# A change to a kernel

A Trainium2 kernel in Tile. Each change is traced through the code before it is run; then its result is given, and at the end why.

## The inputs

From the reference program:

~~~python
kernel_name = 'mk_seq_postln_d1_jaxref_r4_38ffe3'
~~~

The reference program's inputs, by name, type and shape:

~~~text
L0_attn_x: float32 [8, 1024, 256]
L0_attn_qkv_w: float32 [768, 256]
L0_attn_proj_w: float32 [256, 256]
L0_attn_proj_b: float32 [256]
L0_attn_curvature: float32 [1, 4, 1, 1]
L0_ffn_scores: float32 [1024, 8]
L0_ffn_expert_weights: float32 [1024, 2]
L0_ffn_expert_indices: int32 [1024, 2]
L0_ffn_w1: float32 [8, 256, 1024]
L0_ffn_w2: float32 [8, 1024, 256]
L0_ffn_bias: float32 [256]
~~~

## The kernel

This version passes the check below. Parts that the changes do not touch are left out, as marked.

~~~python
import math
from contextlib import ExitStack
import concourse.bass as bass
import concourse.tile as tile
from concourse import mybir
from concourse.masks import make_identity
from concourse._compat import with_exitstack
F32 = mybir.dt.float32
BF16 = mybir.dt.bfloat16
I32 = mybir.dt.int32
U32 = mybir.dt.uint32
AF = mybir.ActivationFunctionType
ALU = mybir.AluOpType
AX = mybir.AxisListType
PSUM = bass.MemoryType.PSUM
DRAM = bass.MemoryType.DRAM
P = 128
T = 1024
C = 256
NH = 16
FF = 1024
NE = 8
NTB = T // P
VW = 17
VROW = 288
NTILE = 2 * T // P + NE - 1
LN_EPS = 1e-5
# ... lines 28 to 33 stand in the diff
    ctx: ExitStack,
    tc: tile.TileContext,
    x: bass.AP,
    xT: bass.AP,
    wT: bass.AP,
    wpT: bass.AP,
    proj_b: bass.AP,
    curv: bass.AP,
    ew: bass.AP,
    ei: bass.AP,
    w1: bass.AP,
    w2: bass.AP,
    fbias: bass.AP,
    cos_t: bass.AP,
    sin_t: bass.AP,
    out: bass.AP,
):
    nc = tc.nc
    B = x.shape[0]
# ... lines 53 to 61 stand in the diff
    identb = cpool.tile([P, P], BF16, name="identb")
    nc.vector.tensor_copy(identb, ident)
    negm = cpool.tile([P, P], BF16, name="negm")
    posm = cpool.tile([P, P], BF16, name="posm")
    for m, v in ((negm, -1e30), (posm, 1e8)):
        nc.gpsimd.memset(m, 0.0)
        nc.gpsimd.affine_select(m, m, [[-1, P]], ALU.is_ge, v, base=0, channel_multiplier=1)
    wsb = cpool.tile([P, 2, 3 * C], F32, name="wsb")
    nc.sync.dma_start(wsb, wT.rearrange("(c p) f -> p c f", p=P))
    wpsb = cpool.tile([P, 2, C], F32, name="wpsb")
    nc.scalar.dma_start(wpsb, wpT.rearrange("(c p) f -> p c f", p=P))
    cosb = cpool.tile([P, NTB, 16], F32, name="cosb")
    nc.scalar.dma_start(cosb, cos_t.rearrange("(t p) d -> p t d", p=P))
    sinb = cpool.tile([P, NTB, 16], F32, name="sinb")
    nc.scalar.dma_start(sinb, sin_t.rearrange("(t p) d -> p t d", p=P))
    pb = cpool.tile([P, C], F32, name="pb")
    nc.scalar.dma_start(pb, proj_b.partition_broadcast(P))
    fb = cpool.tile([P, C], F32, name="fb")
    nc.scalar.dma_start(fb, fbias.partition_broadcast(P))
    def col(name, val):
        t = cpool.tile([P, 1], F32, name=name)
        nc.vector.memset(t, val)
# ... lines 84 to 90 left out
    def rsqrt(x_ap, shape, tag):
        l = small.tile(shape, F32, tag=tag + "l", name=tag + "l")
        nc.scalar.activation(l, x_ap, AF.Ln)
        r = small.tile(shape, F32, tag=tag + "r", name=tag + "r")
        nc.scalar.activation(r, l, AF.Exp, scale=-0.5)
        nc.vector.tensor_tensor(l, x_ap, r, ALU.mult)
        nc.vector.tensor_tensor(l, l, r, ALU.mult)
        nc.vector.tensor_scalar(l, l, -0.5, 1.5, ALU.mult, ALU.add)
# ... lines 99 to 119 left out
    vbufs = []
    for i in range(2):
        v = cpool.tile([P, NTB, VROW], F32, name=f"vbuf{i}")
# ... lines 123 to 126 left out
        vbufs.append(v)
    gw = cpool.tile([P, NTB, 2], F32, name="gw")
    nc.sync.dma_start(gw, ew.rearrange("(t p) k -> p t k", p=P))
    slot = cpool.tile([P, NTB * 2], U32, name="slot")
    texp = cpool.tile([1, NTILE], I32, name="texp")
    def route():
        gi = rp.tile([P, NTB, 2, 2], I32, tag="gi", name="gi")
        nc.sync.dma_start(gi, ei.bitcast(I32).rearrange("(t p) (k w) -> p t k w", p=P, w=2))
        gf = rp.tile([P, NTB * 2], F32, tag="gf", name="gf")
# ... lines 136 to 146 left out
        pr = ps_ms.tile([P, 512], F32, tag="ms", name="pr")
# ... lines 148 to 156 left out
        for c in range(16):
            nc.vector.tensor_tensor(cum[:, c + 1, :], cum[:, c, :], tot[:, c, :], ALU.add)
        ci = rp.tile([P, NE], I32, tag="ci", name="ci")
        nc.vector.tensor_copy(ci, cum[:, 16, :])
        nc.vector.tensor_scalar(ci, ci, P - 1, None, ALU.add)
# ... lines 162 to 166 left out
        for e in range(NE):
            nc.vector.tensor_tensor(
                base[:, e + 1 : e + 2], base[:, e : e + 1], nt[:, e : e + 1], ALU.add
# ... lines 170 to 172 left out
            io, [[1, NTILE]], base=0, channel_multiplier=0, allow_small_or_imprecise_dtypes=True
        )
        te = rp.tile([1, NTILE], F32, tag="te", name="te")
        nc.vector.tensor_scalar(te, io, base[0:1, 1:2], None, ALU.is_ge)
        for e in range(2, NE):
            nc.vector.scalar_tensor_tensor(te, io, base[0:1, e : e + 1], te, ALU.is_ge, ALU.add)
        nc.vector.tensor_copy(texp, te)
        nc.vector.tensor_tensor(
            tot.rearrange("p c e -> p (c e)"), cum[:, 0:16, :].rearrange("p c e -> p (c e)"),
            pr[:, 0:P], ALU.add,
        )
        nc.vector.tensor_scalar(base, base, float(P), None, ALU.mult)
        nc.vector.tensor_tensor(
            tot, tot, base[:, 0:NE].unsqueeze(1).broadcast_to([P, 16, NE]), ALU.add
        )
        nc.vector.tensor_tensor(tot, tot, oh, ALU.mult)
        sf = rp.tile([P, 16], F32, tag="sf", name="sf")
        nc.vector.tensor_reduce(sf, tot, AX.X, ALU.add)
        nc.vector.tensor_copy(slot, sf)
    with tc.tile_pool(name="rp", bufs=1) as rp:
        route()
    p1 = ctx.enter_context(tc.tile_pool(name="p1", bufs=1))
# ... lines 195 to 206 stand in the diff
    )
    def split3(dst, src, sc, tag):
# ... lines 209 to 215 stand in the diff
            nc.vector.scalar_tensor_tensor(r, src, sc, dst[:, 0, :], ALU.mult, ALU.subtract)
        nc.vector.tensor_copy(dst[:, 1, :], r)
        nc.gpsimd.tensor_tensor(dst[:, 2, :], r, dst[:, 1, :], ALU.subtract)
    RUNS = (
        ((0, 0, 3, True), (3, 1, 2, True), (5, 2, 1, True)),
        ((0, 0, 3, False), (3, 0, 2, False), (5, 0, 1, False)),
    )
    def spread(pc, c0, n, rep):
        if rep:
            return pc[:, c0 : c0 + 1, :].broadcast_to([pc.shape[0], n, pc.shape[2]])
# ... lines 226 to 248 stand in the diff
                nc.vector.tensor_tensor(
                    t2[:, :, 0:8], pq3[:, :, 8:16],
                    sinb[:, tb, 0:8].unsqueeze(1).broadcast_to([P, 32, 8]), ALU.mult,
                )
                nc.vector.tensor_tensor(
                    t2[:, :, 8:16], pq3[:, :, 0:8],
                    sinb[:, tb, 8:16].unsqueeze(1).broadcast_to([P, 32, 8]), ALU.mult,
                )
                nc.gpsimd.tensor_tensor(
                    R[:, t, :], R[:, t, :], t2.rearrange("p h d -> p (h d)"), ALU.add
                )
# ... lines 260 to 266 stand in the diff
                nc.scalar.copy(
                    v[:, tb, 0 : NH * VW].rearrange("p (h d) -> p h d", d=VW)[:, :, 0:16],
                    pv[:, 0:C].rearrange("p (h d) -> p h d", d=16),
                )
                sq = p1.tile([P, 2, 160], F32, tag="sq", name="sq")
                nc.scalar.activation(
                    sq, R[:, t, :].rearrange("p (s f) -> p s f", s=2)[:, :, 96:256], AF.Square
                )
                nc.vector.tensor_reduce(
                    ss[:, t, :], sq.rearrange("p s (h d) -> p (s h) d", d=16), AX.X, ALU.add
                )
                yield
            nc.vector.tensor_tensor(
                ss, ss,
                addc.rearrange("p s h -> p (s h)").unsqueeze(1).broadcast_to([P, 4, 20]), ALU.add,
            )
            nc.vector.tensor_scalar(ss, ss, 1e-24, None, ALU.max)
            rs = rsqrt(ss, [P, 4, 20], "nr")
            tt = small.tile([P, 2, 4, 4], F32, tag="tt", name="tt")
            nc.vector.tensor_tensor(
                tt,
                ss.rearrange("p t (s h) -> p s h t", s=2)[:, :, 0:4, :],
# ... lines 289 to 294 left out
            for s in range(2):
                rv = R[:, :, s * C + 160 : s * C + 256].rearrange("p t (h d) -> p t h d", d=16)
# ... lines 297 to 302 left out
            ptt = ps_ms.tile([P, 512], F32, tag="ms", name="ptt")
            nc.tensor.transpose(ptt[0:32, 0:P], tt.rearrange("p s h t -> p (s h t)"), ident)
            pct = p1.tile([32, 3, P], BF16, tag="pct", name="pct")
            split3(pct, ptt[0:32, 0:P], 1.0, "srt")
            for c in range(3):
                nc.sync.dma_start(
                    scr[2][:, :, c, ph * 512 : ph * 512 + 512].rearrange(
                        "s h (t p) -> (s h) t p", p=P
                    ),
                    pct[:, c, :],
                )
            yield
            for hf in range(2):
                for s in range(2):
                    pt = ps_ms.tile([P, 512], F32, tag="ms", name="pt")
                    for t in range(4):
                        o = s * C + hf * P
                        nc.tensor.transpose(pt[:, t * P : (t + 1) * P], R[:, t, o : o + P], ident)
                    pc = p2.tile([P, 3, 512], BF16, tag="pc", name="pc")
                    split3(pc, pt, qsc[:, hf : hf + 1] if s == 0 else 1.0, "sr")
                    for r0, c0, n, rep in RUNS[s]:
                        nc.sync.dma_start(
                            scr[s][
                                hf * P : (hf + 1) * P, r0 : r0 + n, ph * 512 : ph * 512 + 512
                            ],
# ... lines 328 to 401 stand in the diff
        p4 = pt[:, 0:n].rearrange("p (t h d) -> p t h d", h=4, d=32)
        rc = small.tile([P, 4, 4], F32, tag="rc", name="rc")
# ... lines 404 to 410 stand in the diff
                dst, p4[:, t0:t1, :, 0:16],
# ... lines 412 to 418 stand in the diff
            av = ps_av.tile([P, 512], F32, tag="av", name="av")
            last = 4 * c + 3
            def attend(av, pes, kb, qs, last):
                for j in range(4):
                    o = heads[j] * VW
                    nc.tensor.matmul(
                        av[32 * j : 32 * j + 32, qs:512], v[:, kb, o : o + 32], pes[j // 2][:, j % 2, qs:512],
                        start=(kb == 0), stop=(kb == last), tile_position=(0, 32 * j),
                    )
# ... lines 428 to 451 stand in the diff
                yield
# ... lines 453 to 463 stand in the diff
            segs, ncol = {}, 0
# ... lines 465 to 495 stand in the diff
            A, S2, segs, ncol = state[n]
            s2 = S2[:, 0:ncol]
            nc.scalar.activation(s2, s2, AF.Ln, bias=c_m1)
            nc.scalar.activation(s2, s2, AF.Exp, scale=0.5)
# ... lines 500 to 529 stand in the diff
                    slot += i + 1
                    d = pe[:, :, slot, :]
                    nc.gpsimd.affine_select(
# ... lines 533 to 539 stand in the diff
                for kb in range(i + 1):
                    for h in range(4):
                        o = (6 + h) * VW
                        nc.tensor.matmul(
                            av[32 * h : 32 * h + 32, m * P : (m + 1) * P], v[:, kb, o : o + 32],
                            pts[h // 2][:, h % 2, slot, :],
# ... lines 546 to 568 stand in the diff
            st6 = small.tile([P, 6], F32, tag="st6", name="st6")
            nc.vector.bn_stats(st6, z[:, t, :])
            nc.vector.bn_aggr(mv[:, t, :], st6)
        ve = small.tile([P, nt], F32, tag="ve", name="ve")
        nc.vector.tensor_scalar(ve, mv[:, :, 1], LN_EPS, None, ALU.add)
        rs = rsqrt(ve, [P, nt], "ln")
        for t in range(nt):
            nc.vector.tensor_scalar(
                dst[:, t, :], z[:, t, :], mv[:, t, 0:1], rs[:, t : t + 1], ALU.subtract, ALU.mult
            )
    def store(b, ph, z):
        layer_norm(z, 4, z)
# ... lines 581 to 612 stand in the diff
                for t in range(4):
                    for k in range(2):
                        j = (ph * 4 + t) * 2 + k
                        nc.gpsimd.indirect_dma_start(
                            out=xs, out_offset=bass.IndirectOffsetOnAxis(ap=slot[:, j : j + 1], axis=0),
                            in_=xk[:, t, :], in_offset=None,
                        )
                    yield
            for t in range(4):
                nc.gpsimd.tensor_tensor(xk[:, t, :], xk[:, t, :], fb, ALU.add)
            if b == 0:
                nc.sync.dma_start(
                    x1d[ph * 512 : ph * 512 + 512, :].rearrange("(t p) f -> p t f", p=P), xk
                )
            else:
                store(b, ph, xk)
            yield
    def ffn():
        w1v = w1.rearrange("e (c p) f -> e p c f", p=P)
# ... lines 632 to 680 stand in the diff
            nc.sync.dma_start(
                z, x1d[ph * 512 : ph * 512 + 512, :].rearrange("(t p) f -> p t f", p=P)
            )
# ... lines 684 to 690 stand in the diff
                            ap=slot[:, tb * 2 + k : tb * 2 + k + 1], axis=0
                        ),
                    )
                    nc.vector.scalar_tensor_tensor(
                        z[:, t, :], yk, gw[:, tb, k : k + 1], z[:, t, :], ALU.mult, ALU.add
                    )
                yield
            store(0, ph, z)
            yield
# ... lines 700 to 759 stand in the diff
    inv = np.float32(1.0) / np.power(10000.0, np.arange(0, 16, 2) / 16.0).astype(np.float32)
    fr = np.outer(np.arange(T, dtype=np.float32), inv).astype(np.float64)
    cos = np.cos(fr).astype(np.float32)
    sin = np.sin(fr).astype(np.float32)
    return np.concatenate([cos, cos], 1), np.concatenate([sin, -sin], 1)
def kernel(**inputs):
    import numpy as _np
    import concourse.bacc as _bacc
    import concourse.tile as _tile
    from concourse import mybir as _mybir
    from concourse.bass_utils import run_bass_kernel_spmd as _run
    x = _np.ascontiguousarray(inputs["L0_attn_x"])
    cos, sin = _tables()
    ins = {
        "x": x,
        "xT": _np.ascontiguousarray(x.transpose(0, 2, 1)),
        "wT": _np.ascontiguousarray(_np.asarray(inputs["L0_attn_qkv_w"]).T),
        "wpT": _np.ascontiguousarray(_np.asarray(inputs["L0_attn_proj_w"]).T),
        "proj_b": _np.ascontiguousarray(inputs["L0_attn_proj_b"]),
        "curv": _np.ascontiguousarray(inputs["L0_attn_curvature"]),
        "ew": _np.ascontiguousarray(inputs["L0_ffn_expert_weights"]),
# ... lines 781 to 789 left out
    for name, a in ins.items():
        arrays[f"in_{name}_dram"] = a
        args.append(
            nc.dram_tensor(f"in_{name}_dram", a.shape, _mybir.dt.from_np(a.dtype), kind="ExternalInput").ap()
        )
    for i, (shape, dtype) in enumerate(_OUTS):
        dt = _mybir.dt.from_np(_np.dtype(dtype))
        args.append(nc.dram_tensor(f"out_{i}_dram", shape, dt, kind="ExternalOutput").ap())
# ... lines 798 to 802 left out
~~~

## The check

Each version is built for the chip and then run in the instruction-level simulator with its race detector on. The run must end, and the outputs must be finite and agree with the reference within bounds. A version can fail by a data race, a semaphore race, a deadlock, NaN or inf, wrong values, a read of memory that it has not written, or a refusal by the build. The simulator fills memory that was never written with NaN and refuses most reads of bytes that still belong to an earlier tile. Tile gives a tile its slot at its first write; tiles of one tag take their slots in the order in which the code first writes them, while other ready work may be reordered; a deadlock over slots is found when the kernel is built. The race detector takes semaphore waits and drains, with what follows from them, as order. Queue order serves between TensorE's matmuls and transposes, except in the row-tile case below; on another engine it does not order a compute instruction's write after an earlier compute instruction's read, whatever the distance. It also counts as data races, when nothing orders them, two engines on one PSUM bank and 32-partition quadrant, reads included; two matmuls from different row tiles of one tiling mode into one bank and quadrant; and two Pool instructions in which different Q7 cores both read or both write the same 16 partitions, the cores being counted from each operand's start partition. A wait on an engine's compute instruction covers its earlier compute instructions. Most reads of SBUF or PSUM bytes last written under another tensor's name are refused, padding included.

## Change 1, to the kernel above

~~~diff
--- before.py
+++ after.py
@@ -28,6 +28,7 @@
 HYP_EPS = 1e-6
 ARG_MIN = 1.0 + 1e-7
 COUNT = False
+ND, NZ, NMS = 3, 2, 2
 EXPLN = "natural_log_exp_and_others"
 @with_exitstack
 def kernel_body(
@@ -53,9 +54,10 @@
     cpool = ctx.enter_context(tc.tile_pool(name="cpool", bufs=1))
     small = ctx.enter_context(tc.tile_pool(name="small", bufs=2))
     dpool = ctx.enter_context(tc.tile_pool(name="dpool", bufs=2, space=DRAM))
-    ps_st = ctx.enter_context(tc.tile_pool(name="ps_st", bufs=2, space=PSUM))
+    ps_d = ctx.enter_context(tc.tile_pool(name="ps_d", bufs=ND, space=PSUM))
+    ps_z = ctx.enter_context(tc.tile_pool(name="ps_z", bufs=NZ, space=PSUM))
     ps_av = ctx.enter_context(tc.tile_pool(name="ps_av", bufs=1, space=PSUM))
-    ps_ms = ctx.enter_context(tc.tile_pool(name="ps_ms", bufs=3, space=PSUM))
+    ps_ms = ctx.enter_context(tc.tile_pool(name="ps_ms", bufs=NMS, space=PSUM))
     nc.scalar.preload_act_table_set(EXPLN)
     ident = cpool.tile([P, P], F32, name="ident")
     make_identity(nc, ident)
@@ -195,12 +197,12 @@
     p2 = ctx.enter_context(tc.tile_pool(name="p2", bufs=2))
     p3 = ctx.enter_context(tc.tile_pool(name="p3", bufs=3))
     pbig = ctx.enter_context(tc.tile_pool(name="pbig", bufs=4))
-    pw = ctx.enter_context(tc.tile_pool(name="pw", bufs=1))
+    pw = ctx.enter_context(tc.tile_pool(name="pw", bufs=2))
     hypp = ctx.enter_context(tc.tile_pool(name="hypp", bufs=3))
     xs = dpool.tile([NTILE * P, C], F32, tag="xs", name="xs", bufs=1)
     ys = dpool.tile([NTILE * P, C], F32, tag="ys", name="ys", bufs=1)
     x1d = dpool.tile([T, C], F32, tag="x1d", name="x1d", bufs=1)
-    zero = p1.tile([P, C], F32, tag="yT", name="zero")
+    zero = p1.tile([P, C], F32, tag="xk", name="zero")
     nc.vector.memset(zero, 0.0)
     nc.sync.dma_start(
         xs.rearrange("(n p) f -> p n f", p=P), zero.unsqueeze(1).broadcast_to([P, NTILE, C])
@@ -209,7 +211,7 @@
         n = src.shape[0]
         w = src.shape[1]
         nc.scalar.activation(dst[:, 0, :], src, AF.Copy, scale=sc)
-        r = p1.tile([n, w], F32, tag=tag, name="r_" + tag)
+        r = p2.tile([P, 512], F32, tag="tmp", name="r_" + tag)[0:n, 0:w]
         if isinstance(sc, float) and sc == 1.0:
             nc.vector.tensor_tensor(r, src, dst[:, 0, :], ALU.subtract)
         else:
@@ -226,23 +228,29 @@
         return pc[:, c0 : c0 + n, :]
     def prep(b, scr):
         v = vbufs[b % 2]
+        xts = {}
+        def fetch(tb):
+            if tb < NTB:
+                xts[tb] = p2.tile([P, 2, P], F32, tag="xt", name="xt")
+                nc.sync.dma_start(
+                    xts[tb], xT[b].rearrange("(c p) t -> p c t", p=P)[:, :, tb * P : (tb + 1) * P]
+                )
+        fetch(0)
+        yield
         for ph in range(2):
             R = p1.tile([P, 4, 512], F32, tag="R", name=f"R{b}_{ph}")
             ss = small.tile([P, 4, 20], F32, tag="ss", name=f"ss{b}_{ph}")
             for t in range(4):
                 tb = ph * 4 + t
-                if t % 2 == 0:
-                    xt = p1.tile([P, 2, 256], F32, tag="xt", name="xt")
-                    nc.sync.dma_start(
-                        xt, xT[b].rearrange("(c p) t -> p c t", p=P)[:, :, tb * P : tb * P + 256]
-                    )
+                xt = xts.pop(tb)
+                fetch(tb + 1)
                 pq = ps_ms.tile([P, 512], F32, tag="ms", name="pq")
                 for c in range(2):
-                    lhs = xt[:, c, (t % 2) * P : (t % 2 + 1) * P]
+                    lhs = xt[:, c, :]
                     nc.tensor.matmul(pq, lhs, wsb[:, c, 0:512], start=(c == 0), stop=(c == 1))
                 pq3 = pq.rearrange("p (h d) -> p h d", d=16)
                 r3 = R[:, t, :].rearrange("p (h d) -> p h d", d=16)
-                t2 = p1.tile([P, 32, 16], F32, tag="t2", name="t2")
+                t2 = p2.tile([P, 32, 16], F32, tag="tmp", name="t2")
                 nc.vector.tensor_tensor(
                     r3, pq3, cosb[:, tb, :].unsqueeze(1).broadcast_to([P, 32, 16]), ALU.mult
                 )
@@ -260,7 +268,7 @@
                 yield
                 pv = ps_ms.tile([P, 512], F32, tag="ms", name="pv")
                 for c in range(2):
-                    lhs = xt[:, c, (t % 2) * P : (t % 2 + 1) * P]
+                    lhs = xt[:, c, :]
                     nc.tensor.matmul(
                         pv[:, 0:C], lhs, wsb[:, c, 512:768], start=(c == 0), stop=(c == 1)
                     )
@@ -328,74 +336,63 @@
                             spread(pc, c0, n, rep),
                         )
                     yield
-    def load_group(heads, scr, tag, bufs):
-        step = heads[1] - heads[0]
+    def load_head(h, scr, tag, bufs):
         res = []
         for s in range(2):
-            tl = p2.tile([P, 4, T], BF16, tag=f"{tag}{s}", name=f"{tag}{s}", bufs=bufs)
+            tl = p2.tile([P, T], BF16, tag=f"{tag}{s}", name=f"{tag}{s}", bufs=bufs)
             nc.sync.dma_start(
-                tl[0:96, :, :],
-                scr[s].rearrange("(h d) r t -> (d r) h t", d=16)[
-                    :, heads[0] : heads[3] + 1 : step, :
-                ],
-            )
-            if heads[0] == 6:
+                tl[0:96, :], scr[s][16 * h : 16 * h + 16].rearrange("d r t -> (d r) t")
+            )
+            if 6 <= h < 10:
                 for r0, c0, n, rep in RUNS[s]:
                     for i in range(n):
                         c = c0 if rep else c0 + i
                         nc.sync.dma_start(
-                            tl[96 + r0 + i : 97 + r0 + i, :, :], scr[2][s : s + 1, :, c, :]
+                            tl[96 + r0 + i : 97 + r0 + i, :], scr[2][s, h - 6 : h - 5, c, :]
                         )
             res.append(tl)
         return res
-    def row_max(Q, K, nh):
-        nc.gpsimd.memset(K[96:99, 0:nh, :], 1.0)
+    def row_max(qk):
+        nh = len(qk)
+        for Q, K in qk:
+            nc.gpsimd.memset(K[96:99, :], 1.0)
         mx = small.tile([P, nh, NTB], F32, tag="mx", name="mx")
-        def scores(dst, h, i):
-            w = (i + 1) * P
-            for n0 in range(0, w, 512):
-                n1 = min(w, n0 + 512)
-                diag = n1 == w
-                nc.tensor.matmul(
-                    dst[:, n0:n1], Q[0:96, h, i * P : (i + 1) * P], K[0:96, h, n0:n1],
-                    start=True, stop=not diag,
-                )
-                if diag:
-                    nc.tensor.matmul(dst[:, w - P : w], identb, negm, start=False, stop=True)
+        mx2 = small.tile([P, nh, 4], F32, tag="mx2", name="mx2")
         for i in range(NTB):
-            w = (i + 1) * P
-            if i < 4:
-                for a in range(0, nh, 2):
-                    st = ps_st.tile([P, 2, 512], F32, tag="st", name="st_m")
-                    for j in range(2):
-                        scores(st[:, j, :], a + j, i)
-                    nc.vector.tensor_reduce(
-                        mx[:, a : a + 2, i], st[:, :, 0:w], AX.X, ALU.max, negate=True
-                    )
+            for h in range(nh):
+                for n0 in range(0, (i + 1) * P, 512):
+                    w = min(512, (i + 1) * P - n0)
+                    diag = n0 + w == (i + 1) * P
+                    st = ps_z.tile([P, 512], F32, tag="z", name="st_m")
+                    nc.tensor.matmul(
+                        st[:, 0:w], qk[h][0][0:96, i * P : (i + 1) * P], qk[h][1][0:96, n0 : n0 + w],
+                        start=True, stop=not diag,
+                    )
+                    if diag:
+                        nc.tensor.matmul(st[:, w - P : w], identb, negm, start=False, stop=True)
+                    dst = mx[:, h, i : i + 1] if n0 == 0 else mx2[:, h, i - 4 : i - 3]
+                    nc.vector.tensor_reduce(dst, st[:, 0:w], AX.X, ALU.max, negate=True)
                     yield
-            else:
-                for a in range(nh):
-                    st = ps_st.tile([P, 2, 512], F32, tag="st", name="st_m")
-                    sf = st.rearrange("p a b -> p (a b)")
-                    scores(sf, a, i)
-                    nc.vector.tensor_reduce(mx[:, a, i : i + 1], sf[:, 0:w], AX.X, ALU.max, negate=True)
-                    yield
+        nc.vector.tensor_tensor(mx[:, :, 4:8], mx[:, :, 4:8], mx2, ALU.min)
         n = nh * NTB
         pm = ps_ms.tile([P, 512], F32, tag="ms", name="pm")
         nc.tensor.transpose(pm[0:n, 0:P], mx.rearrange("p h i -> p (h i)"), ident)
         pcm = p1.tile([n, 3, P], BF16, tag="pcm", name="pcm")
         split3(pcm, pm[0:n, 0:P], 1.0, "srm")
-        for c in range(3):
-            nc.sync.dma_start(
-                Q[96 + c : 97 + c, 0:nh, :].rearrange("p h (i j) -> p (h i) j", j=P),
-                pcm[:, c, :],
-            )
+        for h, (Q, K) in enumerate(qk):
+            for c in range(3):
+                nc.sync.dma_start(
+                    Q[96 + c : 97 + c, :].rearrange("p (i j) -> p i j", j=P),
+                    pcm[h * NTB : (h + 1) * NTB, c, :],
+                )
         yield
-    def finish_av(av, n, heads, tbs, y):
+    def finish_av(b, av, n, heads, tbs):
         nb = n // P
-        avs = p1.tile([P, 512], F32, tag="avs", name="avs")
+        avs = p2.tile([P, 512], F32, tag="tmp", name="avs")
         nc.vector.tensor_copy(avs[:, 0:n], av[:, 0:n])
         yield
+        if b > 0 and ("close0", b - 1) not in done:
+            yield lambda: ("close0", b - 1) in done
         pt = ps_ms.tile([P, 512], F32, tag="ms", name="pty")
         for t in range(nb):
             nc.tensor.transpose(pt[:, t * P : (t + 1) * P], avs[:, t * P : (t + 1) * P], ident)
@@ -404,7 +401,8 @@
         nc.vector.reciprocal(rc[:, 0:nb, :], p4[:, :, :, 16])
         runs = ((0, nb),) if nb == 1 or tbs[1] - tbs[0] == 1 else tuple((t, t + 1) for t in range(nb))
         for t0, t1 in runs:
-            dst = y[:, tbs[t0] : tbs[t0] + t1 - t0, :].rearrange("p t (h d) -> p t h d", d=16)[
+            yt = get_y(b, tbs[t0] // 4)
+            dst = yt[:, tbs[t0] % 4 : tbs[t0] % 4 + t1 - t0, :].rearrange("p t (h d) -> p t h d", d=16)[
                 :, :, heads[0] : heads[3] + 1 : heads[1] - heads[0], :
             ]
             nc.vector.tensor_tensor(
@@ -412,7 +410,7 @@
                 rc[:, t0:t1, :].unsqueeze(3).broadcast_to([P, t1 - t0, 4, 16]), ALU.mult,
             )
         yield
-    def dot_group(b, heads, Q, K, nmax, y):
+    def dot_group(b, heads, qk, nmax):
         v = vbufs[b % 2]
         pend = None
         for c in range(2):
@@ -428,24 +426,24 @@
             for kb in range(last + 1):
                 qs = max(0, kb * P - c * 512)
                 pes = []
-                for a in range(0, 4, 2):
-                    pe = pbig.tile([P, 2, 512], F32, tag="pe", name="pe")
-                    pes.append(pe)
-                    st = ps_st.tile([P, 2, 512], F32, tag="st", name="st_e")
-                    for j in range(2):
-                        h = a + j
-                        kk = 99 if h < nmax else 96
-                        nc.tensor.matmul(
-                            st[:, j, qs:512], K[0:kk, h, kb * P : (kb + 1) * P],
-                            Q[0:kk, h, c * 512 + qs : (c + 1) * 512], start=True, stop=True,
-                        )
-                    nc.scalar.activation(pe[:, :, qs:512], st[:, :, qs:512], AF.Exp)
-                    if kb >= 4 * c:
+                for h in range(4):
+                    if h % 2 == 0:
+                        pe = pbig.tile([P, 2, 512], F32, tag="pe", name="pe")
+                        pes.append(pe)
+                    st = ps_d.tile([P, 512], F32, tag="st", name="st_e")
+                    kk = 99 if h < nmax else 96
+                    nc.tensor.matmul(
+                        st[:, qs:512], qk[h][1][0:kk, kb * P : (kb + 1) * P],
+                        qk[h][0][0:kk, c * 512 + qs : (c + 1) * 512], start=True, stop=True,
+                    )
+                    nc.scalar.activation(pe[:, h % 2, qs:512], st[:, qs:512], AF.Exp)
+                    if kb >= 4 * c and h % 2 == 1:
                         d = pe[:, :, qs : qs + P]
                         nc.gpsimd.affine_select(
                             d, d, [[0, 2], [1, P]], ALU.is_ge, 0.0, base=0, channel_multiplier=-1
                         )
-                    yield
+                    if h % 2 == 1:
+                        yield
                 if pend:
                     attend(*pend)
                 pend = (av, pes, kb, qs, last)
@@ -453,11 +451,12 @@
             attend(*pend)
             pend = None
             yield
-            yield from finish_av(av, 512, heads, list(range(4 * c, 4 * c + 4)), y)
+            yield from finish_av(b, av, 512, heads, list(range(4 * c, 4 * c + 4)))
     HSETS = ((7,), (6,), (5, 0), (4, 1), (3, 2))
-    def hyp_group(b, Q, K, y):
-        v = vbufs[b % 2]
-        chains = [(iset, h) for iset in HSETS for h in range(4)]
+    def hyp_stream():
+        chains = [(b, iset, h) for b in range(B) for iset in HSETS for h in range(4)]
+        per = len(HSETS) * 4
+        qk = {}
         state = {}
         pts = {}
         def layout(iset):
@@ -465,31 +464,31 @@
             for i in iset:
                 segs[i] = ncol
                 ncol += (i + 1) * P + 1
-            return segs, ncol
+            return segs, ncol + sum(i > 3 for i in iset)
         def s1(n):
-            iset, h = chains[n]
+            b, iset, h = chains[n]
             segs, ncol = layout(iset)
-            A = hypp.tile([P, 1028], F32, tag="A", name="A", bufs=4)
-            S2 = hypp.tile([P, 1028], F32, tag="S2", name="S2", bufs=2)
+            Q, K = qk[b, h]
+            A = hypp.tile([P, 1028], F32, tag="A", name="A", bufs=5)
+            S2 = hypp.tile([P, 1028], F32, tag="S2", name="S2", bufs=3)
             state[n] = (A, S2, segs, ncol)
             for i in iset:
-                w = (i + 1) * P
                 o = segs[i]
-                st = ps_st.tile([P, 2, 512], F32, tag="st", name="st_h")
-                sf = st.rearrange("p a b -> p (a b)")
-                for n0 in range(0, w, 512):
-                    n1 = min(w, n0 + 512)
-                    diag = n1 == w
+                for n0 in range(0, (i + 1) * P, 512):
+                    w = min(512, (i + 1) * P - n0)
+                    diag = n0 + w == (i + 1) * P
+                    st = ps_z.tile([P, 512], F32, tag="z", name="st_h")
                     nc.tensor.matmul(
-                        sf[:, n0:n1], Q[0:102, h, i * P : (i + 1) * P], K[0:102, h, n0:n1],
+                        st[:, 0:w], Q[0:102, i * P : (i + 1) * P], K[0:102, n0 : n0 + w],
                         start=True, stop=not diag,
                     )
                     if diag:
-                        nc.tensor.matmul(sf[:, w - P : w], identb, posm, start=False, stop=True)
-                nc.vector.tensor_scalar(
-                    A[:, o : o + w], sf[:, 0:w], ARG_MIN, None, ALU.max, ALU.min,
-                    accum_out=A[:, o + w : o + w + 1],
-                )
+                        nc.tensor.matmul(st[:, w - P : w], identb, posm, start=False, stop=True)
+                    mcol = o + (i + 1) * P if n0 == 0 else ncol - 1
+                    nc.vector.tensor_scalar(
+                        A[:, o + n0 : o + n0 + w], st[:, 0:w], ARG_MIN, None, ALU.max, ALU.min,
+                        accum_out=A[:, mcol : mcol + 1],
+                    )
             a = A[:, 0:ncol]
             nc.gpsimd.tensor_tensor(S2[:, 0:ncol], a, a, ALU.mult)
         def s2(n):
@@ -500,30 +499,36 @@
             nc.vector.tensor_tensor(A[:, 0:ncol], A[:, 0:ncol], s2, ALU.add)
         def s4(n):
             A, S2, segs, ncol = state[n]
-            h = chains[n][1]
+            h = chains[n][2]
             a = A[:, 0:ncol]
             nc.scalar.activation(a, a, AF.Ln)
             nc.scalar.activation(a, a, AF.Ln, bias=c_heps, scale=kcol[:, h : h + 1])
             nc.scalar.activation(a, a, AF.Exp, scale=-1.0)
             for i, o in segs.items():
                 w = (i + 1) * P
+                if i > 3:
+                    nc.vector.tensor_tensor(
+                        A[:, o + w : o + w + 1], A[:, o + w : o + w + 1], A[:, ncol - 1 : ncol], ALU.max
+                    )
                 nc.vector.tensor_scalar(
                     A[:, o : o + w], A[:, o : o + w], A[:, o + w : o + w + 1], None, ALU.subtract
                 )
         def s6(n):
             A, S2, segs, ncol = state.pop(n)
-            iset, h = chains[n]
+            b, iset, h = chains[n]
             if h % 2 == 0:
                 pts[h // 2] = pbig.tile([P, 2, 8, P], F32, tag="peh", name="pe_h", bufs=2)
             pe = pts[h // 2]
-            st = ps_st.tile([P, 8, P], F32, tag="st", name="st_t")
             slot = 0
-            for i in iset:
-                for kb in range(i + 1):
-                    o = segs[i] + kb * P
-                    nc.tensor.transpose(st[:, slot, :], A[:, o : o + P], ident)
-                    slot += 1
-            nc.scalar.activation(pe[:, h % 2, 0:slot, :], st[:, 0:slot, :], AF.Exp)
+            blocks = [segs[i] + kb * P for i in iset for kb in range(i + 1)]
+            for s0 in range(0, len(blocks), 4):
+                st = ps_ms.tile([P, 4, P], F32, tag="ms", name="st_t")
+                part = blocks[s0 : s0 + 4]
+                for q, o in enumerate(part):
+                    nc.tensor.transpose(st[:, q, :], A[:, o : o + P], ident)
+                nc.scalar.activation(
+                    pe[:, h % 2, s0 : s0 + len(part), :], st[:, 0 : len(part), :], AF.Exp
+                )
             if h % 2 == 1:
                 slot = -1
                 for i in iset:
@@ -533,7 +538,8 @@
                         d, d, [[0, 2], [1, P]], ALU.is_ge, 0.0, base=0, channel_multiplier=-1
                     )
         def s7(n):
-            iset, h = chains[n]
+            b, iset, h = chains[n]
+            v = vbufs[b % 2]
             av = ps_ms.tile([P, 512], F32, tag="ms", name="av_h")
             slot = 0
             for m, i in enumerate(iset):
@@ -546,23 +552,35 @@
                             start=(kb == 0), stop=(kb == i), tile_position=(0, 32 * h),
                         )
                     slot += 1
-            yield from finish_av(av, len(iset) * P, [6, 7, 8, 9], list(iset), y)
+            yield from finish_av(b, av, len(iset) * P, [6, 7, 8, 9], list(iset))
         N = len(chains)
-        for n in range(N + 3):
+        yield lambda: ("prep", 0) in done
+        for h in range(4):
+            qk[0, h] = load_head(6 + h, scrs[0], f"sh{h}", 1)
+        yield
+        D2, D4, D6 = 2, 3, 4
+        for n in range(N + D6):
             if n < N:
                 s1(n)
-                yield
-            if 0 <= n - 1 < N:
-                s2(n - 1)
-                yield
-            if 0 <= n - 2 < N:
-                s4(n - 2)
-                yield
-            if 0 <= n - 3 < N:
-                s6(n - 3)
-                yield
-                if chains[n - 3][1] == 3:
-                    yield from s7(n - 3)
+                b, h = n // per, n % 4
+                if n % per >= per - 4 and b + 1 < B:
+                    yield lambda: ("prep", b + 1) in done
+                    qk[b + 1, h] = load_head(6 + h, scrs[b + 1], f"sh{h}", 1)
+                yield
+            if 0 <= n - D2 < N:
+                s2(n - D2)
+                yield
+            if 0 <= n - D4 < N:
+                s4(n - D4)
+                yield
+            if 0 <= n - D6 < N:
+                m = n - D6
+                s6(m)
+                yield
+                if chains[m][2] == 3:
+                    yield from s7(m)
+                    if m % per == per - 1:
+                        done.add(("hyp", m // per))
     def layer_norm(z, nt, dst):
         mv = small.tile([P, nt, 2], F32, tag="mv", name="mv")
         for t in range(nt):
@@ -581,32 +599,30 @@
         nc.sync.dma_start(
             out[b, ph * 512 : ph * 512 + 512, :].rearrange("(t p) f -> p t f", p=P), z
         )
-    def close(b, y):
+    def close(b):
         for ph in range(2):
             xk = p1.tile([P, 4, C], F32, tag="xk", name="xk")
             nc.sync.dma_start(
                 xk, x[b, ph * 512 : ph * 512 + 512, :].rearrange("(t p) f -> p t f", p=P)
             )
+            yield
+            y = get_y(b, ph)
             for t in range(4):
                 nc.gpsimd.tensor_tensor(xk[:, t, :], xk[:, t, :], pb, ALU.add)
-            yT = p1.tile([P, 2, 512], F32, tag="yT", name="yT")
-            for f in range(2):
                 pt = ps_ms.tile([P, 512], F32, tag="ms", name="ptt")
-                for t in range(4):
-                    nc.tensor.transpose(
-                        pt[:, t * P : (t + 1) * P], y[:, ph * 4 + t, f * P : (f + 1) * P], ident
-                    )
-                nc.vector.tensor_copy(yT[:, f, :], pt)
-                yield
-            for t in range(4):
+                for f in range(2):
+                    nc.tensor.transpose(pt[:, f * P : (f + 1) * P], y[:, t, f * P : (f + 1) * P], ident)
+                yT = p2.tile([P, 2, P], F32, tag="yT", name="yT")
+                nc.vector.tensor_copy(yT.rearrange("p f t -> p (f t)"), pt[:, 0:C])
+                yield
                 pp = ps_ms.tile([P, 512], F32, tag="ms", name="pp")
                 for f in range(2):
                     nc.tensor.matmul(
-                        pp[:, 0:C], yT[:, f, t * P : (t + 1) * P], wpsb[:, f, :],
-                        start=(f == 0), stop=(f == 1),
+                        pp[:, 0:C], yT[:, f, :], wpsb[:, f, :], start=(f == 0), stop=(f == 1)
                     )
                 nc.vector.tensor_tensor(xk[:, t, :], xk[:, t, :], pp[:, 0:C], ALU.add)
                 yield
+            done.add((f"close{ph}", b))
             layer_norm(xk, 4, xk)
             yield
             if b == 0:
@@ -632,49 +648,61 @@
         w2v = w2.rearrange("e (k p) f -> e p k f", p=P)
         for g0 in range(0, NTILE, 2):
             tiles = list(range(g0, min(NTILE, g0 + 2)))
-            hT = pw.tile([P, 2, 8, P], F32, tag="hT", name="hT")
+            hT = pw.tile([P, 2, 8, P], F32, tag="hT", name="hT", bufs=1)
             regs = {}
             for n, j in enumerate(tiles):
                 regs[j] = nc.sync.value_load(texp[0:1, j : j + 1], min_val=0, max_val=NE - 1)
-                w1t = pw.tile([P, 2, FF], F32, tag="fw", name="w1t")
-                nc.sync.dma_start(w1t, w1v[bass.ds(regs[j], 1)].rearrange("e p c f -> (e p) c f"))
                 xg = p1.tile([P, C], F32, tag="xg", name="xg")
                 nc.sync.dma_start(xg, xs[j * P : (j + 1) * P, :])
-                px = ps_ms.tile([P, 512], F32, tag="ms", name="px")
-                for c in range(2):
-                    nc.tensor.transpose(px[:, c * P : (c + 1) * P], xg[:, c * P : (c + 1) * P], ident)
-                xgT = p1.tile([P, 2, P], F32, tag="xgT", name="xgT")
-                nc.vector.tensor_copy(xgT.rearrange("p c t -> p (c t)"), px[:, 0:C])
-                yield
                 for q in range(2):
+                    w1t = pw.tile([P, 2, 512], F32, tag="fw", name="w1t")
+                    nc.sync.dma_start(
+                        w1t,
+                        w1v[bass.ds(regs[j], 1)].rearrange("e p c f -> (e p) c f")[
+                            :, :, q * 512 : (q + 1) * 512
+                        ],
+                    )
+                    yield
+                    if q == 0:
+                        px = ps_ms.tile([P, 512], F32, tag="ms", name="px")
+                        for c in range(2):
+                            nc.tensor.transpose(
+                                px[:, c * P : (c + 1) * P], xg[:, c * P : (c + 1) * P], ident
+                            )
+                        xgT = p1.tile([P, 2, P], F32, tag="xgT", name="xgT")
+                        nc.vector.tensor_copy(xgT.rearrange("p c t -> p (c t)"), px[:, 0:C])
+                        yield
                     ph = ps_ms.tile([P, 4, P], F32, tag="ms", name="ph")
                     for k in range(4):
-                        fo = (q * 4 + k) * P
                         for c in range(2):
                             nc.tensor.matmul(
-                                ph[:, k, :], w1t[:, c, fo : fo + P], xgT[:, c, :],
+                                ph[:, k, :], w1t[:, c, k * P : (k + 1) * P], xgT[:, c, :],
                                 start=(c == 0), stop=(c == 1),
                             )
                     nc.vector.tensor_copy(hT[:, n, q * 4 : q * 4 + 4, :], ph)
+            for n, j in enumerate(tiles):
+                if n == 0:
+                    with tc.tile_critical():
+                        m = len(tiles)
+                        nc.scalar.activation(hT[:, 0:m], hT[:, 0:m], AF.Gelu)
+                        nc.scalar.preload_act_table_set(EXPLN)
+                for q in range(2):
+                    w2t = pw.tile([P, 8, P], F32, tag="fw", name="w2t")
+                    nc.sync.dma_start(
+                        w2t,
+                        w2v[bass.ds(regs[j], 1)].rearrange("e p k f -> (e p) k f")[
+                            :, :, q * P : (q + 1) * P
+                        ],
+                    )
                     yield
-            with tc.tile_critical():
-                m = len(tiles)
-                nc.scalar.activation(hT[:, 0:m], hT[:, 0:m], AF.Gelu)
-                nc.scalar.preload_act_table_set(EXPLN)
-            yield
-            for n, j in enumerate(tiles):
-                w2t = pw.tile([P, 8, C], F32, tag="fw", name="w2t")
-                nc.sync.dma_start(w2t, w2v[bass.ds(regs[j], 1)].rearrange("e p k f -> (e p) k f"))
-                pf = ps_ms.tile([P, 512], F32, tag="ms", name="pf")
-                for k in range(8):
-                    nc.tensor.matmul(
-                        pf[:, 0:C], hT[:, n, k, :], w2t[:, k, :],
-                        start=(k == 0), stop=(k == 7),
-                    )
-                yo = p2.tile([P, C], F32, tag="yo", name="yo")
-                nc.vector.tensor_copy(yo, pf[:, 0:C])
-                nc.sync.dma_start(ys[j * P : (j + 1) * P, :], yo)
-                yield
+                    pf = ps_ms.tile([P, 512], F32, tag="ms", name="pf")
+                    for k in range(8):
+                        nc.tensor.matmul(
+                            pf[:, 0:P], hT[:, n, k, :], w2t[:, k, :], start=(k == 0), stop=(k == 7)
+                        )
+                    yo = p2.tile([P, P], F32, tag="yo", name="yo")
+                    nc.vector.tensor_copy(yo, pf[:, 0:P])
+                    nc.sync.dma_start(ys[j * P : (j + 1) * P, q * P : (q + 1) * P], yo)
     def ffn_out():
         for ph in range(2):
             z = p1.tile([P, 4, C], F32, tag="xk", name="z")
@@ -684,7 +712,7 @@
             for t in range(4):
                 tb = ph * 4 + t
                 for k in range(2):
-                    yk = p2.tile([P, C], F32, tag="yo", name="yk")
+                    yk = p2.tile([P, C], F32, tag="yk", name="yk")
                     nc.gpsimd.indirect_dma_start(
                         out=yk, out_offset=None, in_=ys,
                         in_offset=bass.IndirectOffsetOnAxis(
@@ -700,60 +728,90 @@
     def both(g1, n1, g2, n2):
         i = j = 0
         while g1 is not None or g2 is not None:
-            if g2 is None or (g1 is not None and (i + 1) * n2 <= (j + 1) * n1):
+            first = g2 is None or (g1 is not None and (i + 1) * n2 <= (j + 1) * n1)
+            r = next(g1 if first else g2, 1)
+            if first:
                 i += 1
-                if next(g1, 1) == 1:
-                    g1 = None
-                else:
-                    yield
+                g1 = None if r == 1 else g1
             else:
                 j += 1
-                if next(g2, 1) == 1:
-                    g2 = None
-                else:
-                    yield
-    def dots(b, y, scr):
+                g2 = None if r == 1 else g2
+            if r != 1:
+                yield r
+    done = set()
+    scrs = {}
+    ys_att = {}
+    def get_y(b, ph):
+        if (b, ph) not in ys_att:
+            for i in range(2):
+                ys_att[b, i] = p2.tile([P, 4, C], F32, tag="y", name=f"y{b}_{i}", bufs=3)
+        return ys_att[b, ph]
+    def new_scratch(b):
+        scrs[b] = [
+            dpool.tile([C, 6, T], BF16, tag=f"scr{s}", name=f"scr{s}_{b}") for s in range(2)
+        ] + [dpool.tile([2, 4, 3, T], BF16, tag="scrt", name=f"scrt_{b}")]
+    def later(g, n):
+        for _ in range(n):
+            yield
+        yield from g
+    def dot_stream():
         G1, G2, G3 = (1, 2, 3, 4), (0, 5, 10, 15), (11, 12, 13, 14)
-        q3 = load_group(G3, scr, "sd", 2)
-        q1 = load_group(G1, scr, "sd", 2)
+        def load(b, heads):
+            return [load_head(h, scrs[b], "sd", 8) for h in heads]
+        yield lambda: ("prep", 0) in done
+        q3 = load(0, G3)
         yield
-        yield from both(dot_group(b, G3, *q3, 0, y), 46, row_max(*q1, 4), 25)
-        q2 = load_group(G2, scr, "sd", 2)
-        yield from both(dot_group(b, G1, *q1, 4, y), 46, row_max(*q2, 2), 13)
-        yield from dot_group(b, G2, *q2, 2, y)
-    def hyps(b, y, scr):
-        q = load_group((6, 7, 8, 9), scr, "sh", 1)
-        yield
-        yield from hyp_group(b, *q, y)
+        for b in range(B):
+            q1 = load(b, G1)
+            yield from both(dot_group(b, G3, q3, 0), 44, later(row_max(q1), 8), 60)
+            q2 = load(b, G2)
+            yield from both(dot_group(b, G1, q1, 4), 44, later(row_max(q2[0:2]), 6), 34)
+            if b + 1 < B:
+                yield lambda: ("prep", b + 1) in done
+                q3 = load(b + 1, G3)
+            yield from dot_group(b, G2, q2, 2)
+            done.add(("dot", b))
+    def prep_stream():
+        for b in range(1, B):
+            yield lambda: b < 2 or (("hyp", b - 2) in done and ("dot", b - 2) in done)
+            new_scratch(b)
+            yield from prep(b, scrs[b])
+            done.add(("prep", b))
+    def close_stream():
+        for b in range(B):
+            yield lambda: ("hyp", b) in done and ("dot", b) in done
+            yield from close(b)
+            done.add(("close", b))
+    def expert_stream():
+        yield lambda: ("close", 0) in done
+        yield from ffn()
+        yield from ffn_out()
     def merge(streams):
-        st = [[g, n, s, e, 0] for g, n, s, e in streams]
+        st = [[g, n, s, e, 0, None] for g, n, s, e in streams]
         while st:
-            k = min(st, key=lambda q: q[2] + (q[3] - q[2]) * q[4] / q[1])
+            go = [q for q in st if q[5] is None or q[5]()]
+            k = min(go, key=lambda q: q[2] + (q[3] - q[2]) * q[4] / q[1])
             k[4] += 1
-            if next(k[0], 1) == 1:
+            r = next(k[0], 1)
+            if r == 1:
                 st.remove(k)
                 if COUNT:
                     print("steps", k[0].__name__, k[4], "of", k[1])
-    def experts():
-        yield from ffn()
-        yield from ffn_out()
-    def new_scratch(b):
-        return [
-            dpool.tile([C, 6, T], BF16, tag=f"scr{s}", name=f"scr{s}_{b}") for s in range(2)
-        ] + [dpool.tile([2, 4, 3, T], BF16, tag="scrt", name=f"scrt_{b}")]
-    scr = new_scratch(0)
-    merge([(prep(0, scr), 29, 0.0, 1.0)])
-    streams = []
-    for b in range(B):
-        y = p2.tile([P, NTB, C], F32, tag="y", name=f"y{b}")
-        streams.append((hyps(b, y, scr), 92, b, b + 1.05))
-        streams.append((dots(b, y, scr), 166, b, b + 1.05))
-        if b + 1 < B:
-            scr = new_scratch(b + 1)
-            streams.append((prep(b + 1, scr), 29, b + 0.1, b + 0.75))
-        streams.append((close(b, y), 17, b + 1.1, b + 1.5))
-    streams.append((experts(), 116, 1.6, max(B - 0.2, 1.9)))
-    merge(streams)
+            else:
+                k[5] = r
+    new_scratch(0)
+    for _ in prep(0, scrs[0]):
+        pass
+    done.add(("prep", 0))
+    merge(
+        [
+            (hyp_stream(), 92 * B, 0.0, B),
+            (dot_stream(), 210 * B, 0.0, B),
+            (prep_stream(), 31 * (B - 1), 0.1, B - 1.3),
+            (close_stream(), 25 * B, 1.02, B + 0.3),
+            (expert_stream(), 116, 1.4, max(B - 0.1, 1.9)),
+        ]
+    )
 _OUTS = [((8, 1024, 256), "float32")]
 def _tables():
     import numpy as np
~~~

### Trace

1. Hunks in order.
 - Constants and pools: `ps_st` and three `ms` banks become `ps_d` 3, `ps_z` 2, `ps_av` 1, `ps_ms` 2.
 - `pw` gets 2 bufs; `zero` moves to tag `xk`.
 - `split3`: `r` moves to `p2` tag `tmp` (2 slots).
 - `prep`: `xt` is prefetched per block; `t2` moves to `tmp`.
 - `load_head` gives one tile per head: `sd0/1` with 8 slots, `sh{h}0/1` with 1.
 - `row_max` goes one bank at a time, with `mx2`.
 - `finish_av`: `avs` moves to `tmp`, and a gate on `("close0", b - 1)` is added.
 - `dot_group` uses one bank per head.
 - The hyperbolic group becomes one stream over all b; A has 5 slots, S2 3.
 - `close`, `ffn`, `yk`: smaller tiles, new tags.
 - `merge` honours yielded conditions; `y` is split in two halves over 3 slots.

2. PSUM total: 3 + 2 + 1 + 2 = 8 banks, which is all of them. `st`, `z` and `ms` tiles are each [P,512] fp32, one bank. This fits.

3. SBUF change. Removed: yT 4096, t2 2048, avs 2048, sr 2048, srt and srm 512 each, y 4096; 15360 B. Added: `tmp` 4096, yT 2048, `yo`/`yk` net 1024, A and S2 2 × 4112; 15392 B, plus `mx2` at about 128. `xt`, `sd`, `sh`, `fw` keep their totals. Growth is about 160 B, and the full total cannot be formed.

4. Are the new columns inside A? `layout((7,))` gives 1025 + 1 = 1026 ≤ 1028; `(5,0)` gives 769 + 129 + 1 = 899. `mcol` is `ncol - 1` only for the second piece of i > 3, and `s4` folds it in with `ALU.max`. For i = 4 to 7 there are exactly two pieces. Before that, `s2` reads all `ncol` columns, and each is written by the pieces or by `accum_out`. `mx2` likewise gets index i-4 for every i ≥ 4, and negated maxima combine by `ALU.min`. Closed.

5. Do `y` halves run out? `get_y` makes two tiles per b over 3 slots. Batch b writes only after close0 of b-1, so `y(b-1)_0` is released and `y(b-1)_1`, `y(b)_0`, `y(b)_1` fill three slots. Closed.

6. Does the gate hold anything scarce? In `finish_av`, `avs = p2.tile([P, 512], F32, tag="tmp", name="avs")` is written, then `yield`, then `yield lambda: ("close0", b - 1) in done`. Its only readers, the transposes into `pt` (tag `ms`), are emitted after the gate. So a gated stream holds one `tmp` slot. Two streams call it, dot and hyp, and there are two `tmp` slots. The question is whether both can be gated at once while `prep` asks for `tmp`.

7. Merge positions, B = 8 (`_OUTS` shape). Per call: hyp 1/92 = 0.01087, dot 1/210, prep 6.6/217 = 0.03041 from 0.1, close 7.28/200 = 0.0364 from 1.02.

8. Hyp. Two opening yields; n = 0 to 3 give 1, 1, 2, 3; each later n gives 4, plus 2 at n = 7, 11, 15, 19, 23, plus 1 at n = 16 to 19. Through n = 23 that is 2 + 7 + 80 + 10 + 4 = 103. Call 104, at 103/92 = 1.120, adds `("hyp", 0)`. n = 24 to 26 use calls 104 to 115, n = 27 uses 116 to 119, and call 120 at 1.293 runs `s7` of batch 1 and writes its `avs`. Call 121 at 1.304 meets the gate.

9. Close. Call 1 at 1.02 yields its condition, and it is freed by hyp call 104. Call 2 loads `xk`; calls 3 to 10 are the eight transpose and projection steps; call 11, position 1.02 + 10 × 0.0364 = 1.384, adds `("close0", 0)`. Hyp at 1.304 is therefore gated.

10. Dot. A `dot_group` yields 15 for c = 0 and 27 for c = 1 with the printed `yield` of line 452 in the kb loop; `row_max` with 4 heads yields 49, plus 8. Batch 0 ends after about 217 calls (1.03). In batch 1 the first `avs` is written at g1's 14th step, with about 19 row_max steps interleaved, near call 250, position about 1.19. Close0 of batch 0 is not done, so dot is gated as well; `both` passes the lambda up, so the whole dot stream stops. From 1.293 to 1.384 both `tmp` slots belong to gated `avs` tiles.

11. Prep in that window. Batch 2 starts once `("hyp", 0)` and `("dot", 0)` hold, at 1.120. Printed yields per batch: 1 for the fetch, per half 8 + 1 + 4. That makes 28 with the condition, against the author's 31; left-out lines 289 to 302 may hold one more yield per half, giving 30, with the odd remaining call the finish. Both counts are followed.
 - With 30: call 32 fetches, calls 33 to 40 are the four t blocks, and call 40 is at 0.1 + 39 × 0.03041 = 1.286. Call 41 (1.317) is the norm part. Call 42 (1.347) does `ptt` and `split3(pct, ptt[0:32, 0:P], 1.0, "srt")`. Call 43 (1.377) does the first `pt` and its `split3`.
 - With 28: `ptt` falls at 1.256, and the `pt`/`split3` steps at 1.286, 1.317, 1.347 and 1.377.
 Either way at least two `split3` calls are emitted after the second `avs` and before close0 at 1.384.

12. What those calls need. The first writes `r = p2.tile([P, 512], F32, tag="tmp"...)`, for which no slot is free until a gated `avs` is read by its transposes. Its source in `ms` is read by the subtraction that writes `r`, so the `ms` bank stays held. The second `split3` holds the second `ms` bank the same way, its `r` standing behind the first.

13. Could the scheduler run the `avs` transposes earlier, since other ready work may be reordered? They write `pt = ps_ms.tile([P, 512], F32, tag="ms", name="pty")`, a later tile of tag `ms`, and tiles of one tag take slots in the order of the code's first writes. `NMS` is 2 and both banks are held. Close call 10 (1.3476), whose `pp` lies among these, either passes through the free bank (30) or is stuck too (28). So the cycle is: `r` waits for `avs`, `avs` waits for `pty`, `pty` waits for an `ms` bank, and that bank waits for `r`. Engine timing does not enter, because emission order is fixed by Python.

14. Remaining places. `kk` is 96, 99 or 102 from partition 0, so these matmuls have no differing row tiles. `attend` column tiles are unchanged. `r` sliced `[0:n, 0:w]` reads only what it wrote. The `xt` prefetch holds two tiles over two slots: `fetch(tb + 1)` precedes the reads of `xt`, and with two slots the next one waits only for block tb-1. In `hyp_stream`, the new `sh` heads load after the last `s1` of that head.

15. Weighing. The slot cycle over `tmp` and `ms` arises in batch 1 under either step count and would be found when the kernel is built, before any value or race. The uncertainty lies in the hidden yields and in the exact slot policy. The forecast is a deadlock.

Verdict before the run: it deadlocks (chance of passing: 14 in 100).

### Result

The version deadlocked.

~~~text
DeadlockException: Deadlock detected!
Tile w1t_5696 (needed by I-5697, InstDMACopy from kernel.py::659) is waiting for a slot of tag 'fw' of pool 'pw' (bufs=2); all of that tag's slots are held by w1t_5656, w1t_5673.
Tile xt_4193 (needed by I-4194, InstDMACopy from kernel.py::235) is waiting for a slot of tag 'xt' (without tag= or offset=, a tile's tag is its name) of pool 'p2' (bufs=2); all of that tag's slots are held by xt_3366, xt_4036.
Tile r_srt_3468 (needed by I-3469, InstTensorTensor from kernel.py::216) is waiting for a slot of tag 'tmp' of pool 'p2' (bufs=2); all of that tag's slots are held by avs_3279, avs_3441.
Tile pty_3524 (needed by I-3525, InstMatmult from kernel.py::398) is waiting for a slot of tag 'ms' of pool 'ps_ms' (bufs=2); all of that tag's slots are held by pt_3479, ptt_3464.
Tile A_3729 (needed by I-3733, InstTensorScalarPtr from kernel.py::488) is waiting for a slot of tag 'A' (without tag= or offset=, a tile's tag is its name) of pool 'hypp' (bufs=5); all of that tag's slots are held by A_3111, A_3232, A_3312, A_3356, A_3651.
Tile st_h_3738 (needed by I-3739, InstMatmult from kernel.py::481) is waiting for a slot of tag 'z' of pool 'ps_z' (bufs=2); all of that tag's slots are held by st_h_3731, st_h_3734.
Tile xk_5974 (needed by I-5975, InstDMACopy from kernel.py::605) is waiting for a slot of tag 'xk' (without tag= or offset=, a tile's tag is its name) of pool 'p1' (bufs=1); all of that tag's slots are held by xk_4303.
If the tiles on a line above must be live at the same time, raise bufs= for their tag or give some of them another tag.
  line 856, in kernel: with _tile.TileContext(nc) as tc:
~~~

## Trying a fix

Steps 12 and 13 found it: `avs_3279` and `avs_3441` hold `tmp`, `r_srt_3468` waits, `ptt_3464` and `pt_3479` hold `ms`, `pty_3524` waits. This repair writes `avs` after the gate. A similar overlap on the single `xk` slot threatens `ffn_out` and the last `close`.

~~~diff
--- before.py
+++ after.py
@@ -389,9 +389,9 @@
     def finish_av(b, av, n, heads, tbs):
         nb = n // P
-        avs = p2.tile([P, 512], F32, tag="tmp", name="avs")
-        nc.vector.tensor_copy(avs[:, 0:n], av[:, 0:n])
         yield
         if b > 0 and ("close0", b - 1) not in done:
             yield lambda: ("close0", b - 1) in done
+        avs = p2.tile([P, 512], F32, tag="tmp", name="avs")
+        nc.vector.tensor_copy(avs[:, 0:n], av[:, 0:n])
         pt = ps_ms.tile([P, 512], F32, tag="ms", name="pty")
         for t in range(nb):
@@ -780,5 +780,7 @@
     def close_stream():
         for b in range(B):
-            yield lambda: ("hyp", b) in done and ("dot", b) in done
+            yield lambda: (
+                ("hyp", b) in done and ("dot", b) in done and (b < B - 1 or "out" in done)
+            )
             yield from close(b)
             done.add(("close", b))
@@ -786,5 +788,7 @@
         yield lambda: ("close", 0) in done
         yield from ffn()
+        yield lambda: ("close", B - 2) in done
         yield from ffn_out()
+        done.add("out")
     def merge(streams):
         st = [[g, n, s, e, 0, None] for g, n, s, e in streams]
~~~

Each `tmp` tile now gets its readers within one step. A gated hyperbolic stream keeps `av_h` in one `ms` bank; the other bank serves steps that each finish their own tile. The last `close` waits for `ffn_out`, so `z` and `xk` never overlap, and the conditions form no circle. No space is added. The risks are a SBUF total that cannot be formed, hidden yields, and a race that the deadlock hid. Chance of passing: 72 in 100.

The patched version passed the check.

The run confirms that the patch cures the cycle, for the check; the patched version was not run on a chip. `av` and the `av_h` bank are now held through the gate. The hunks that order `ffn_out` and the last `close` were not tested alone, so the `xk` overlap is not proven. They give up any overlap between those two, and `ffn_out` also waits for close B - 2.

## Why change 1 failed

The rule is Tile's first-write order within a tag, from the check's text: a later `ms` tile cannot pass the `ms` tiles before it, even when the transposes that write it would free what those wait for. Before the change, `avs`, `t2`, `srt`, `sr` and `srm` had separate tags, and no gate stood between the `avs` copy and its transposes.

On a chip. The build stops while the instructions are being ordered, so no program exists and nothing reaches a chip.

The trace in hindsight. Steps 6 to 13 reach the reported cycle; step 13 decides it.

Step 11 rested on a guess about left-out yields and kept two counts. The message favours the 30 branch: ptt_3464 comes after avs_3441, whereas 28 would put `ptt` at 1.256, before 1.293. Numbering from ptt_3464 through its `split3`, three DMAs and one `pp` step reaches pt_3479, as step 13's 30 case orders them.

Step 14 is false in "`kk` is 96, 99 or 102": the code gives `kk = 99 if h < nmax else 96`; 102 is the separate `Q[0:102` slice in `s1`. The verdict does not depend on it. The patched version passed with the gate before the `avs` write, which bears out step 6's concern.

To carry over. When scratch tiles of several interleaved streams are merged into one tag, check whether a stream can stop at a condition between a tile's write and its last read. If so, count slots with every such stream stopped, and follow the second tag that the late reader needs.
